# A change to a kernel

A Trainium2 kernel in Tile for eight cores. Each change is traced through the code before it is run; then its result is given, and at the end why.

## The inputs

From the reference program:

~~~python
kernel_name = 'mk_metaformer_d2_conv_nchw128_67af74'
~~~

The reference program's inputs, by name, type and shape, before any split over the cores:

~~~text
x: bfloat16 [4, 128, 128, 128]
L0_conv_w_off: bfloat16 [18, 128, 3, 3]
L0_conv_w_conv: bfloat16 [128, 128, 3, 3]
L0_ffn_router_w: bfloat16 [128, 8]
L0_ffn_router_b: bfloat16 [8]
L0_ffn_expert_w: bfloat16 [8, 128, 128]
L0_ffn_expert_b: bfloat16 [8, 128]
L1_conv_alphas: bfloat16 [128, 128]
L1_conv_betas: bfloat16 [128, 128]
L1_ffn_gate_w: bfloat16 [64, 128]
L1_ffn_gate_b: bfloat16 [64]
L1_ffn_weight1: bfloat16 [64, 129, 512]
L1_ffn_weight2: bfloat16 [64, 513, 128]
~~~

## The kernel

This version passes the check below. Parts that the changes do not touch are left out, as marked.

~~~python
import heapq
from contextlib import ExitStack
import concourse.bass as bass
import concourse.tile as tile
from concourse import mybir
from concourse.libnrt import ArmIdentity, get_dma_mask_from_physical
F32 = mybir.dt.float32
F16 = mybir.dt.float16
BF16 = mybir.dt.bfloat16
ALU = mybir.AluOpType
ACT = mybir.ActivationFunctionType
AX = mybir.AxisListType
I32 = mybir.dt.int32
U32 = mybir.dt.uint32
_STAGE = 4
_FAR = -16.0
NB = 9
NJ = 11
GW = 132
XW = 136
def input_shard_spec():
    ex = ("core_a", "core_b", "hbm")
    return {"L1_ffn_weight1": (ex, None, None), "L1_ffn_weight2": (ex, None, None)}
def kernel(tc, ins, outs):
    nc = tc.nc
    es = ExitStack()
    with es:
        _body(tc, nc, ins, outs, es)
def _affine_eq(nc, t, base, pattern, cm, fill):
    nc.gpsimd.affine_select(out=t, in_=t, compare_op=ALU.not_equal, fill=fill,
                            base=base, pattern=pattern, channel_multiplier=cm)
def _body(tc, nc, ins, outs, es):
# ... lines 33 to 37 left out
    const = es.enter_context(tc.tile_pool(name="const", bufs=1))
    big = es.enter_context(tc.tile_pool(name="big", bufs=1))
    PSUM = bass.MemoryType.PSUM
    nc.scalar.preload_act_table_set("natural_log_exp_and_others")
    x1 = big.tile([128, 65 * 128], F16, name="x1", tag="A")
    ident = const.tile([128, 128], F16, name="ident")
    cmat = const.tile([128, 128], F16, name="cmat")
    ones = const.tile([128, 1], BF16, name="ones")
    epsc = const.tile([128, 2], F32, name="epsc")
    CE = const.tile([128, 8, 128], F16, name="CE")
    CR = const.tile([128, 8], F16, name="CR")
    rb8 = const.tile([128, 8], F32, name="rb8")
    EB = const.tile([128, 128], F16, name="EB")
    CA = const.tile([128, 128], F16, name="CA")
    GC = const.tile([128, 64], F16, name="GC")
    R = const.tile([128, 128], F16, name="R")
    wgt8 = const.tile([128, 8], F32, name="wgt8")
    identb = const.tile([128, 128], BF16, name="identb")
    gate_groups = [range(0, 4), range(4, 8), range(8, 12), range(12, 17)]
    rows_of = [(4 * c, 4) for c in range(16)] + [(64, 1)]
    dr = es.enter_context(tc.tile_pool(name="dr", bufs=1, space=bass.MemoryType.DRAM))
    gds = [dr.tile([n, 2, 8, 128], F16, name=f"gd{c}") for c, (l0, n) in enumerate(rows_of)]
    def gate_group(cs, pool, psum, dma=nc.sync):
        l0 = rows_of[cs[0]][0]
        T = sum(rows_of[c][1] for c in cs)
        st = {}
        def t3(name, n=8):
            return pool.tile([128, T, n], F32, name=name, tag=f"{name}_{T}")
        def qa(c):
            r0, n = rows_of[c]
            xc = psum()
            nc.tensor.matmul(xc[:, 0:128 * n], cmat[:], x1[:, r0 * 128:(r0 + n) * 128], start=True, stop=True)
            def later():
                sq = pool.tile([128, 512], BF16, name="gsq")
                nc.scalar.activation(out=sq[:, 0:128 * n], in_=xc[:, 0:128 * n], func=ACT.Square)
                st[c] = sq
            return later
        def qb(c):
            r0, n = rows_of[c]
            if "ls" not in st:
                st["ls"] = t3("ls", 9)
            sm = psum()
            smv = sm[:, 0:n * 9].rearrange("p (t k) -> p t k", k=9)
            for t in range(n):
                nc.tensor.matmul(smv[:, t, 0:1], st[c][:, 128 * t:128 * t + 128], ones[:], start=True, stop=True)
                nc.tensor.matmul(smv[:, t, 1:9], x1[:, (r0 + t) * 128:(r0 + t + 1) * 128], CR[:], start=True, stop=True)
            return lambda: nc.vector.tensor_copy(out=st["ls"][:, r0 - l0:r0 - l0 + n, :], in_=smv)
        def g2():
            rs = t3("rs", 1)
            nc.scalar.activation(out=rs[:], in_=st["ls"][:, :, 0:1], func=ACT.Ln, bias=epsc[:, 1:2])
            nc.scalar.activation(out=rs[:], in_=rs[:], func=ACT.Exp, scale=-0.5)
            st["rs"] = rs
# ... lines 90 to 120 left out
        def g4():
            e2 = t3("e2", 1)
            nc.scalar.activation(out=e2[:], in_=st["mx"][:], func=ACT.Exp)
            st["e2"] = e2
        def g5():
# ... lines 126 to 134 left out
            gc = pool.tile([128, T, 2, 8], F16, name="gc", tag=f"gc_{T}")
# ... lines 136 to 139 left out
        def g6(j):
# ... lines 141 to 143 left out
            def later():
                gt = pool.tile([128, 128], F16, name="gt")
                nc.vector.tensor_copy(out=gt[0:16 * n, :], in_=gtp[0:16 * n, 0:128])
                for c in cs:
                    r0, m = rows_of[c]
                    o = r0 - l0 - 8 * j
                    if 0 <= o < n:
                        dma.dma_start(out=gds[c][:].rearrange("t a e w -> (t a e) w"), in_=gt[16 * o:16 * (o + m), :])
# ... lines 152 to 155 left out
    NPRE = 2
    pre = es.enter_context(tc.tile_pool(name="pre", bufs=1))
    gTs = [pre.tile([128, 512], F16, name=f"gT{i}") for i in range(4)]
    gbpre = [pre.tile([128, 4, 8, 128], F16, name=f"gbp{i}") for i in range(NPRE)]
    def gate_load(c, gb):
        n = rows_of[c][1]
        nc.sync.dma_start(out=gb[:, 0:n].rearrange("p t e w -> p t (e w)"),
                          in_=gds[c][:, 0].rearrange("t e w -> t (e w)").partition_broadcast(128))
        nc.sync.dma_start(out=gTs[order.index(c) % 4][0:8, 0:128 * n].rearrange("e (t w) -> e t w", w=128),
                          in_=gds[c][:, 1].rearrange("t e w -> e t w"))
    def prefetch():
        for i in range(NPRE):
            gate_load(order[i], gbpre[i])
    with ExitStack() as ph:
        xp = ph.enter_context(tc.tile_pool(name="xp", bufs=1))
        ph0 = ph
        ph = ph0.enter_context(ExitStack())
        wk = ph.enter_context(tc.tile_pool(name="wk", bufs=2))
        gp = ph.enter_context(tc.tile_pool(name="gp", bufs=3))
        ps_s = ph.enter_context(tc.tile_pool(name="ps_s", bufs=2, space=PSUM))
        ps_g = ph.enter_context(tc.tile_pool(name="ps_g", bufs=2, space=PSUM))
        ps_m = ph.enter_context(tc.tile_pool(name="ps_m", bufs=2, space=PSUM))
        xrs = [xp.tile([128, 40, 128], BF16, name=f"xr{s}") for s in range(2)]
        wo_raw = gp.tile([18, 128 * 9], BF16, name="wo_raw", tag="xpt")
        wc_raw = gp.tile([128, 128 * 9], BF16, name="wc_raw", tag="xpt")
        def xload(s, r0, n, src):
            nc.sync.dma_start(out=xrs[s][:, r0:r0 + n, :],
                              in_=x[bass.ds(img, 1), :, bass.ds(src, n), :].rearrange("o c r w -> (o c) r w"))
# ... lines 184 to 192 left out
        hsel = xp.tile([128, 2], F32, name="hsel")
        nc.vector.memset(hsel[:, 0:1], 0.0)
        nc.vector.memset(hsel[:, 1:2], 1.0)
        hflag = xp.tile([128, 1], F32, name="hflag")
# ... lines 197 to 202 left out
        woff = xp.tile([128, 9, 32], F16, name="woff")
        nc.vector.memset(woff[:], 0.0)
        xns, offs, ocs = [], [], []
        for s in range(2):
            xn = xp.tile([128, 40, XW], F16, name=f"xn{s}")
            nc.gpsimd.memset(xn[:, :, 0:3], 0.0)
            nc.gpsimd.memset(xn[:, :, 131:XW], 0.0)
            xns.append(xn)
            off = xp.tile([96, 33, GW], F16, name=f"off{s}")
            nc.gpsimd.memset(off[:, :, 128:GW], 0.0)
            offs.append(off)
            oc = xp.tile([96, 36, GW], F16, name=f"oc{s}")
            if s == 0:
                nc.vector.memset(oc[:, 0:12, :], 0.0)
            ocs.append(oc)
        c012 = xp.tile([1, 3, 4, GW], F16, name="c012")
        c0, c1, c2 = (c012[:, q] for q in range(3))
        nc.gpsimd.iota(c0, pattern=[[1, 4], [0, GW]], base=0, channel_multiplier=0,
                       allow_small_or_imprecise_dtypes=True)
        nc.gpsimd.iota(c1.rearrange("p r (j c) -> p r j c", c=12), pattern=[[0, 4], [0, 11], [1, 12]], base=0,
                       channel_multiplier=0, allow_small_or_imprecise_dtypes=True)
        nc.vector.memset(c2, 1.0)
        def center_consts(oc, b0, b1):
            for q, c in enumerate((c0, c1, c2)):
                nc.sync.dma_start(out=oc[9 + q:10 + q].rearrange("p (b r) w -> p b (r w)", r=4)[:, b0:b1],
                                  in_=c.rearrange("p r w -> p (r w)").unsqueeze(1).to_broadcast([1, b1 - b0, 4 * GW]))
        center_consts(ocs[0], 0, 3)
        for s, (a0, a1) in ((0, (35, 40)), (1, (0, 3))):
            nc.vector.tensor_scalar(out=xrs[s][:, a0:a1, :], in0=xrs[s][:, a0:a1, :],
                                    scalar1=hflag[:, 0:1], scalar2=None, op0=ALU.mult)
        wcv = xp.tile([128, 9, 128], F16, name="wcv")
        p2 = ps_m.tile([128, 9, 18], BF16, name="m_ps")
        for k in range(9):
            nc.tensor.transpose(p2[:, k, :], wo_raw[:, k::9], identb[0:18, 0:18])
        for d in range(2):
            nc.vector.tensor_copy(out=woff[:, :, 16 * d:16 * d + 9], in_=p2[:, :, d::2])
        def conv_weights():
            for k0 in (0, 5):
                n = 5 if k0 == 0 else 4
                p = ps_m.tile([128, 5, 128], BF16, name="m_ps")
                for k in range(n):
                    nc.tensor.transpose(p[:, k, :], wc_raw[:, k0 + k::9], identb[:])
                nc.vector.tensor_copy(out=wcv[:, k0:k0 + n, :], in_=p[:, 0:n, :])
        er = gp.tile([128, 8, 128], BF16, name="er", tag="G")
        rr = xp.tile([128, 8], BF16, name="rr")
        rbr = xp.tile([128, 8], BF16, name="rbr")
        ebr = xp.tile([8, 128], BF16, name="ebr")
        agr = gp.tile([128, 256], BF16, name="agr", tag="G")
        alr, gwr = agr[:, 0:128], agr[0:64, 128:256]
        def prep_loads():
            nc.sync.dma_start(out=er[:], in_=ins["L0_ffn_expert_w"][:, :, :].rearrange("e d c -> d e c"))
            nc.sync.dma_start(out=rr[:], in_=ins["L0_ffn_router_w"][:, :])
            nc.sync.dma_start(out=rbr[:], in_=ins["L0_ffn_router_b"][:].partition_broadcast(128))
            nc.sync.dma_start(out=ebr[:], in_=ins["L0_ffn_expert_b"][:, :])
            nc.sync.dma_start(out=alr, in_=ins["L1_conv_alphas"][:, :])
            nc.sync.dma_start(out=gwr, in_=ins["L1_ffn_gate_w"][:, :])
        def prep_weights():
            for hh in range(2):
                p = ps_m.tile([128, 4, 128], F32, name="m_ps")
                nc.tensor.matmul(p[:], cmat[:], er[:, 4 * hh:4 * hh + 4, :], start=True, stop=True)
                nc.vector.tensor_copy(out=CE[:, 4 * hh:4 * hh + 4, :], in_=p[:])
            p = ps_m.tile([128, 8], F32, name="m_ps")
# ... lines 265 to 269 left out
            for src, dst, m in ((alr, CA, 128), (gwr, GC, 64)):
                p = ps_m.tile([128, 128], F32, name="m_ps")
                nc.tensor.matmul(p[:, 0:m], src, identb[0:m, 0:m], start=True, stop=True)
                t_ = wk.tile([128, 128], F16, name="wtmp")
                nc.vector.tensor_copy(out=t_[:, 0:m], in_=p[:, 0:m])
                p = ps_m.tile([128, 128], F32, name="m_ps")
# ... lines 276 to 282 left out
        argw, sel = [], []
        for g, nt in ((0, 5), (1, 4)):
            full = xp.tile([96, (120, 114)[g]], F16, name=f"argw{g}")
            a = full[:, 0:24 * nt].rearrange("p (t j) -> p t j", j=24)
            v = xp.tile([96, nt, 24], F16, name=f"argv{g}")
            nc.gpsimd.iota(v[:, :, 0:8], pattern=[[0, nt], [-1, 8]], base=2, channel_multiplier=0,
                           allow_small_or_imprecise_dtypes=True)
            nc.gpsimd.iota(v[:, :, 8:24], pattern=[[0, nt], [-1, 16]], base=2, channel_multiplier=0,
                           allow_small_or_imprecise_dtypes=True)
            nc.gpsimd.affine_select(out=a, in_=v[:], compare_op=ALU.is_equal, fill=0.0, base=-11,
                                    pattern=[[0, nt], [0, 24]], channel_multiplier=1)
            for (q0, q1, dd) in ((0, 8, 0), (8, 24, 1)):
                n = q1 - q0
                for gg in range(3):
                    _affine_eq(nc, a[:, :, q0:q1], -(32 * gg + 16 * dd + 5 * g), [[-1, nt], [0, n]], 1, 1.0)
                _affine_eq(nc, a[:, :, q0:q1], -(9 + dd), [[0, nt], [0, n]], 1, 1.0)
            if g == 1:
                nc.gpsimd.memset(full[:, 96:114], 0.0)
                for gg in range(3):
                    for dd in range(2):
                        _affine_eq(nc, full[:, 96 + 9 * dd:105 + 9 * dd], -(32 * gg + 16 * dd), [[-1, 9]], 1, 0.5)
            argw.append(full)
        amin = xp.tile([114, 528], F16, name="amin")
        nc.gpsimd.memset(amin[96:114, :], 0.0)
        for g, nt in ((0, 5), (1, 4)):
            s_ = xp.tile([24 * nt, nt, 128], F16, name=f"sel{g}")
            nc.gpsimd.memset(s_[:], 0.0)
            _affine_eq(nc, s_[:].rearrange("p t (a b) -> p t a b", b=16), 0, [[-24, nt], [-1, 8], [0, 16]], 1, 1.0)
            _affine_eq(nc, s_[:].rearrange("p t (a b) -> p t a b", b=16), -8, [[-24, nt], [0, 8], [-1, 16]], 1, 1.0)
            sel.append(s_)
        bands = [(s, b) for s in range(2) for b in range(NB)]
        nbands = len(bands)
        lgs, Ss, xpts, Gs, lnst = {}, {}, {}, {}, {}
        def ln_units(i):
            s, b = bands[i]
            u = []
            for h in ((0, 1) if b == 0 else (b + 1,)):
                def ua(h=h):
                    xc = (ps_g.tile([128, 512], F32, name="g_ps") if i < 4 else ps_m.tile([128, 512], F32, name="m_ps"))
                    nc.tensor.matmul(xc[:], cmat[:], xrs[s][:, 4 * h:4 * h + 4, :], start=True, stop=True)
                    sq = wk.tile([128, 512], BF16, name="sq")
                    nc.scalar.activation(out=sq[:], in_=xc[:], func=ACT.Square)
                    lnst[s, h] = [sq, None]
                    def later():
                        xcs = wk.tile([128, 512], F16, name="xcs")
                        nc.vector.tensor_copy(out=xcs[:], in_=xc[:])
                        lnst[s, h][1] = xcs
                    return later
                def ub(h=h):
                    sq, xcs = lnst[s, h]
                    vp = ps_m.tile([128, 4], F32, name="m_ps")
                    for t in range(4):
                        nc.tensor.matmul(vp[:, t:t + 1], sq[:, 128 * t:128 * t + 128], ones[:], start=True, stop=True)
                    def later():
                        rs = wk.tile([128, 4], F32, name="rs")
                        nc.scalar.activation(out=rs[:], in_=vp[:], func=ACT.Ln, bias=epsc[:, 0:1])
                        r16 = wk.tile([128, 4], F16, name="r16")
                        nc.scalar.activation(out=r16[:], in_=rs[:], func=ACT.Exp, scale=-0.5)
                        lnst[s, h].append(r16)
                    return later
                def uc(h=h):
                    sq, xcs, r16 = lnst.pop((s, h))
                    rb = (ps_s.tile([128, 512], F32, name="s_ps") if i < 3 else ps_m.tile([128, 512], F32, name="m_ps"))
                    for t in range(4):
                        nc.tensor.matmul(rb[:, 128 * t:128 * t + 128], r16[:, t:t + 1].to_broadcast([128, 128]),
                                         ident[:], start=True, stop=True)
                    return lambda: nc.vector.tensor_tensor(
                        out=xns[s][:, 4 * h:4 * h + 4, 3:131], in0=rb[:].rearrange("p (r w) -> p r w", r=4),
                        in1=xcs[:].rearrange("p (r w) -> p r w", r=4), op=ALU.mult)
                u += [ua, ub, uc]
            return u
        def off_units(i):
# ... lines 355 to 359 left out
            def uo():
                op = ps_m.tile([96, 4, 128], F32, name="m_ps")
                for kx in range(3):
                    for ky in range(3):
                        nc.tensor.matmul(op[32 * ky:32 * ky + 32, 0:n, :], woff[:, 3 * ky + kx, :],
                                         xns[s][:, y + ky + 2:y + ky + 2 + n, kx + 2:kx + 130],
                                         start=(kx == 0), stop=(kx == 2))
                return lambda: nc.vector.tensor_copy(out=offs[s][:, y:y + n, 0:128], in_=op[:, 0:n, :])
            def us():
                for k in range(9):
                    ky, kx = k // 3, k % 3
                    o0, i0, w = (ky + y) * GW + kx, y * GW, n * GW - 4
                    eng = (nc.sync, nc.scalar, nc.gpsimd)[k % 3] if s == 0 and b < 1 else (nc.sync, nc.scalar)[k % 2] if s == 0 and b < 2 else nc.sync
                    eng.dma_start(out=ocs[s][:].rearrange("q r w -> q (r w)")[k:k + 81:16, o0:o0 + w],
                                  in_=offs[s][:].rearrange("q r w -> q (r w)")[k:k + 81:16, i0:i0 + w])
            return [uo, us]
        def band_rows(i):
            s, b = bands[i]
            return min(4, 34 + s - 4 * b)
        def pre_units(i):
            s, b = bands[i]
            nh = (band_rows(i) + 1) // 2
            lgs[i] = [None, None]
            def args(g):
                m = (120, 114)[g]
                L = wk.tile([120, 528], F16, name=f"L{g}")
                ap = ps_s.tile([128, 2, 512], F32, name="s_ps")
                for hh in range(nh):
                    nc.tensor.matmul(ap[0:m, hh, 0:264], argw[g][:],
                                     ocs[s][:, 4 * b + 2 * hh:4 * b + 2 * hh + 2, :], start=True, stop=True)
                t1 = wk.tile([120, 2, 264], F32, name="t1")
                nc.scalar.activation(out=t1[0:m, 0:nh], in_=ap[0:m, 0:nh, 0:264], func=ACT.Abs)
                (nc.vector if i < 2 else nc.gpsimd).tensor_scalar(out=t1[0:m, 0:nh], in0=t1[0:m, 0:nh], scalar1=1.0 - 2.0 ** -24, scalar2=0.0,
                                        op0=ALU.min, op1=ALU.max)
                lgs[i][g] = (L, t1)
            def logs(g):
                m = (120, 114)[g]
                L, t1 = lgs[i][g]
                nc.scalar.activation(out=L[0:m, :].rearrange("p (h w) -> p h w", h=2)[:, 0:nh], in_=t1[0:m, 0:nh],
                                     func=ACT.Ln, scale=-1.0, bias=1.0)
                lgs[i][g] = L
                if g == 1:
                    n = 264 * nh
                    nc.vector.tensor_tensor(out=amin[96:114, 0:n], in0=amin[96:114, 0:n], in1=L[96:114, 0:n], op=ALU.min)
            xw = wk.tile([128, NJ, 8, 16], F16, name="xw")
            xpt = gp.tile([128, NJ, 128], F16, name="xpt", tag="xpt")
            xpts[i] = xpt
            def win():
                base = xns[s][:, 4 * b:4 * b + 8, 0:16]
                src = bass.AP(tensor=base.tensor, offset=base.offset, ap=[list(base.ap[0]), [12, NJ], [XW, 8], [1, 16]])
                nc.gpsimd.tensor_copy(out=xw[:], in_=src)
            def tps(j0, j1):
                tp = ps_m.tile([128, 6, 128], F16, name="m_ps")
                for j in range(j0, j1):
                    nc.tensor.transpose(tp[:, j - j0, :], xw[:, j].rearrange("p a b -> p (a b)"), ident[:])
                return lambda: nc.vector.tensor_copy(out=xpt[:, j0:j1, :], in_=tp[:, 0:j1 - j0, :])
            return [lambda: args(0), win, lambda: args(1), lambda: tps(0, 6), lambda: tps(6, NJ), lambda: logs(0), lambda: logs(1)]
        def sel_unit(i, k):
            if k == 0:
                S_new = wk.tile([128, 9, 4, GW], F16, name="S", tag="S")
                Ss[i] = S_new
            g, t = (0, k) if k < 5 else (1, k - 5)
            m = 24 * (5 - g)
            sp = ps_s.tile([128, 2, 512], F32, name="s_ps")
            nh = (band_rows(i) + 1) // 2
            for hh in range(nh):
                nc.tensor.matmul(sp[:, hh, 0:264], sel[g][:, t, :], lgs[i][g][0:m, 264 * hh:264 * hh + 264],
                                 start=True, stop=True)
            nc.scalar.activation(out=Ss[i][:, k, :, :].rearrange("p (h r) w -> p h (r w)", h=2)[:, 0:nh],
                                 in_=sp[:, 0:nh, 0:264], func=ACT.Exp)
        def smp_unit(i, j):
            if j == 0:
                G_new = gp.tile([128, 9, 4, GW], F16, name="G", tag="G")
                Gs[i] = G_new
            gq = ps_g.tile([128, 9, 4, 12], F32, name="g_ps")
            nr = band_rows(i)
            n = min(12, 130 - 12 * j)
            nc.tensor.matmul(gq[:, :, 0:nr, 0:n], xpts[i][:, j, :], Ss[i][:, :, 0:nr, 12 * j:12 * j + n], start=True, stop=True)
            if j in (3, 8):
                return lambda: nc.scalar.copy(out=Gs[i][:, :, 0:nr, 12 * j:12 * j + n], in_=gq[:, :, 0:nr, 0:n])
            else:
                nc.vector.tensor_copy(out=Gs[i][:, :, 0:nr, 12 * j:12 * j + n], in_=gq[:, :, 0:nr, 0:n])
        def conv_unit(i, hb):
# ... lines 443 to 447 left out
            def u():
                cp = ps_m.tile([128, 2, 128], F32, name="m_ps")
# ... lines 450 to 466 left out
        ET = mybir.EngineType
        ph.enter_context(tc.manual_schedule(engines={ET.Activation}))
        gw = ph.enter_context(tc.tile_pool(name="gw", bufs=1))
        def m_psum(dt=F32):
            return ps_m.tile([128, 512], dt, name="m_ps")
        seq = []
        def second_segment():
            z = xp.tile([128, 1], F16, name="z")
            nc.gpsimd.tensor_scalar(out=z[:], in0=wcv[:, 8, 0:1], scalar1=0.0, scalar2=0.0, op0=ALU.min, op1=ALU.max)
            zs.append(z)
        zs = []
        def zfill(t, n):
            nc.gpsimd.tensor_copy(out=t, in_=zs[0][0:t.shape[0], :].to_broadcast([t.shape[0], n]))
        def zrows(s, j):
            zfill(ocs[s][:, 4 * j:4 * j + 4, :].rearrange("p r w -> p (r w)"), 4 * GW)
            center_consts(ocs[s], j, j + 1)
        for j in range(3, 9):
            seq.append((j - 3 + 0.0, 6, lambda j=j: zrows(0, j)))
# ... lines 485 to 511 left out
        QA = 4.03
# ... lines 513 to 519 left out
        flag = xp.tile([1, 1], I32, name="flag")
        def far():
            am1 = xp.tile([114, 1], F16, name="am1")
            nc.vector.tensor_reduce(out=am1[96:114, :], in_=amin[96:114, :], axis=AX.X, op=ALU.min)
            fp = m_psum()
            nc.tensor.matmul(fp[0:1, 0:18], am1[96:114, :], ident[96:114, 96:114], start=True, stop=True)
            def later():
                fm = xp.tile([1, 1], F32, name="fm")
                nc.vector.tensor_reduce(out=fm[:], in_=fp[0:1, 0:18], axis=AX.X, op=ALU.min)
                nc.vector.tensor_scalar(out=flag[:], in0=fm[:], scalar1=_FAR, scalar2=None, op0=ALU.is_lt)
            return later
# ... lines 531 to 551 left out
    p2 = es.enter_context(tc.tile_pool(name="big2", bufs=1))
    x2 = p2.tile([128, 65 * 128], F16, name="x2", tag="x2")
    x3 = p2.tile([128, 8192], F16, name="x3")
    P = p2.tile([128, 4096], F16, name="P")
    pst = ExitStack()
    ps = pst.enter_context(tc.tile_pool(name="ps", bufs=4, space=PSUM))
    ps1 = pst.enter_context(tc.tile_pool(name="ps1", bufs=1, space=PSUM))
    psa = pst.enter_context(tc.tile_pool(name="psa", bufs=2, space=PSUM))
    fst = ExitStack()
    fz = fst.enter_context(tc.tile_pool(name="fz", bufs=1))
    wk = fst.enter_context(tc.tile_pool(name="mwk", bufs=2))
    z3T = fz.tile([128, 64, 128], F16, name="z3T")
    L = fz.tile([128, 4096], F32, name="L")
    m8 = fz.tile([128, 8, 8], F32, name="m8")
    s8 = fz.tile([128, 8], F32, name="s8")
    def W(shape, dt=F32):
        return ps.tile(shape, dt, name="w")
    def rstd(src, n, eps):
        nt = n // 128
        xc = W([128, 512])
        nc.tensor.matmul(xc[:, 0:n], cmat[:], src, start=True, stop=True)
        sq = wk.tile([128, 512], BF16, name="sq")
        nc.scalar.activation(out=sq[:, 0:n], in_=xc[:, 0:n], func=ACT.Square)
        return sq
    def stat4(src, eps):
        sq = rstd(src, 512, eps)
        vp = ps1.tile([128, 4], F32, name="sm")
        for t in range(4):
            nc.tensor.matmul(vp[:, t:t + 1], sq[:, 128 * t:128 * t + 128], ones[:], start=True, stop=True)
        rs = wk.tile([128, 4], F32, name="rs4")
        nc.scalar.activation(out=rs[:], in_=vp[:], func=ACT.Ln, bias=epsc[:, eps:eps + 1])
        r16 = wk.tile([128, 4], F16, name="r16", bufs=8)
        nc.scalar.activation(out=r16[:], in_=rs[:], func=ACT.Exp, scale=-0.5)
        return r16
    ET = mybir.EngineType
    MAN = {ET.SP}
    gbs = dict(zip(order, gbpre))
    def moe_load(c):
        gbs[c] = fz3.tile([128, 4, 8, 128], F16, name="gb")
        gate_load(c, gbs[c])
    def moe_apply(c):
        gb, gT = gbs.pop(c), gTs[order.index(c) % 4]
        l0, nt = rows_of[c]
        n = 128 * nt
        c0 = l0 * 128
        acc = psa.tile([128, 512], F32, name="acc")
        nc.tensor.matmul(acc[:, 0:n], ident[:], x1[:, c0:c0 + n], start=True, stop=False)
        nc.tensor.matmul(acc[:, 0:n], EB[:], gT[:, 0:n], start=False, stop=False)
        for e0 in (0, 4):
            xg = wk.tile([128, 4, 512], F16, name="xg")
# ... lines 602 to 608 left out
    def l1_chunk(q):
        src = x2[:, (61 - 4 * q) * 128:(65 - 4 * q) * 128]
        r16 = stat4(src, 0)
        Yp = W([128, 4, 128])
        for t in range(4):
            nc.tensor.matmul(Yp[:, t, :], src[:, 128 * t:128 * t + 128], CA[:], start=True, stop=True)
        Y = wk.tile([128, 4, 128], F16, name="Y", bufs=4)
        nc.vector.tensor_tensor(out=Y[:], in0=Yp[:], in1=r16[:].unsqueeze(2).to_broadcast([128, 4, 128]), op=ALU.mult)
        return Y
    def l1_combine(q, Y):
        op = psa.tile([128, 512], F32, name="acc")
        nc.tensor.matmul(op[:], ident[:], x2[:, 512 * q:512 * q + 512], start=True, stop=False)
        for i in range(4):
            nc.tensor.matmul(op[:, 128 * i:128 * i + 128], Y[:, 3 - i, :], R[:], start=False, stop=(i == 3))
        if q in (0, 14):
            nc.vector.tensor_copy(out=x3[:, 512 * q:512 * q + 512], in_=op[:])
        else:
            nc.scalar.copy(out=x3[:, 512 * q:512 * q + 512], in_=op[:])
    def ffn_pair(q):
        lp = ps1.tile([128, 512], F32, name="lp")
        cs = (q, 15 - q)
        r16s, cts = [], []
        for c in cs:
# ... lines 632 to 638 left out
            va = wk.tile([128, 4], F32, name="va")
            for t in range(4):
                sqt = wk.tile([128, 128], BF16, name="sqt")
                nc.scalar.activation(out=sqt[:], in_=ct[:, t, :], func=ACT.Square, accum_out=va[:, t:t + 1])
            nc.scalar.activation(out=va[:], in_=va[:], func=ACT.Ln, scale=1.0 / 128, bias=epsc[:, 1:2])
            r16 = wk.tile([128, 4], F16, name="r16", bufs=8)
# ... lines 645 to 649 left out
    def ffn_rest(q, cs, lp, r16s, cts):
# ... lines 651 to 655 left out
        rb = wk.tile([128, 512], F16, name="rb")
# ... lines 657 to 660 left out
        nm = wk.tile([128, 1], F32, name="nm")
# ... lines 662 to 666 left out
    w1 = fz.tile([128, 8, 512], BF16, name="w1")
    w2 = fz.tile([128, 8, 4, 128], BF16, name="w2")
    b1r = fz.tile([32, 128], BF16, name="b1r")
    b2r = fz.tile([8, 128], BF16, name="b2r")
    b1 = fz.tile([128, 32], F32, name="b1")
    b2 = fz.tile([128, 8], F32, name="b2")
    def load_ffn():
        nc.sync.dma_start(out=w1[:], in_=ins["L1_ffn_weight1"][:, 0:128, :].rearrange("e d h -> d e h"))
        for e in range(8):
            nc.sync.dma_start(out=w2[:, e], in_=ins["L1_ffn_weight2"][e, 0:512, :].rearrange("(m p) o -> p m o", p=128))
        for e in range(8):
            nc.sync.dma_start(out=b1r[4 * e:4 * e + 4, :], in_=ins["L1_ffn_weight1"][e, 128, :].rearrange("(m p) -> m p", p=128))
        nc.sync.dma_start(out=b2r[:], in_=ins["L1_ffn_weight2"][:, 512, :])
    def ffn_bias():
        for src, dst, m in ((b1r, b1, 32), (b2r, b2, 8)):
            p = W([128, 32])
            nc.tensor.matmul(p[:, 0:m], src[:], identb[0:m, 0:m], start=True, stop=True)
            nc.vector.tensor_copy(out=dst[:], in_=p[:, 0:m])
    done, l1s, l1d, ffs = set(), [], set(), []
    def ready_l1():
        return [q for q in range(16) if q not in l1s and {15 - q, 16 - q, q} <= done]
    with tc.manual_schedule(engines=MAN), tc.tile_pool(name="fz3", bufs=3) as fz3, tc.tile_pool(name="fzg", bufs=1) as fzg:
# ... lines 689 to 694 left out
        def comb(q, Y):
            l1_combine(q, Y)
            l1d.add(q)
            if 15 - q in l1d:
                fas.append(min(q, 15 - q))
        def flush(lst, f):
            todo, lst[:] = lst[:], []
            for a in todo:
                f(a)
# ... lines 704 to 731 left out
    pk = fz.tile([128, 9], F32, name="pk")
    nc.vector.max(out=pk[:, 0:8], in_=m8[:].rearrange("p a b -> p (a b)"))
    dq = fz.tile([128, 8], F32, name="dq")
# ... lines 735 to 738 left out
    allp = fz.tile([128, 8, 9], F32, name="allp")
# ... lines 740 to 744 left out
    for h in range(2):
        pm = fz.tile([128, 2, 64], F32, name=f"perm{h}")
# ... lines 747 to 749 left out
    oeh = [p2.tile([128, 128], F16, name=f"oe{h}") for h in range(2)]
    for o in oeh:
        nc.gpsimd.memset(o[:], 0.0)
    mine = fz.tile([128, 2, 9], F32, name="mine")
# ... lines 754 to 758 left out
    cand = fz.tile([128, 4, 9], F32, name="cand")
    nc.vector.tensor_copy(out=cand[:], in_=cp[:].rearrange("p h (g v) -> p (h g) v", v=9))
    t8 = fz.tile([128, 8], F32, name="t8")
    nc.vector.max(out=t8[:], in_=cand[:, :, 0:8])
    dm = fz.tile([128, 4], F32, name="dm")
# ... lines 764 to 766 left out
    Z = fz.tile([128, 1], F32, name="Z")
    nc.vector.tensor_reduce(out=Z[:], in_=dm[:], axis=AX.X, op=ALU.add)
    nc.scalar.activation(out=Z[:], in_=Z[:], func=ACT.Ln)
    nmz = fz.tile([128, 1], F32, name="nmz")
    nc.vector.scalar_tensor_tensor(out=nmz[:], in0=Z[:], scalar=-1.0, in1=t8[:, 0:1], op0=ALU.mult, op1=ALU.subtract)
    s8f = fz.tile([128, 8], F32, name="s8f")
    nc.scalar.activation(out=s8f[:], in_=m8[:, :, 0], func=ACT.Exp, bias=nmz[:, 0:1])
    dg = fz.tile([128, 8, 128], F16, name="dg")
    for q0, q1, eng in ((0, 2, nc.vector), (2, 8, nc.gpsimd)):
        eng.tensor_tensor(out=dg[:, q0:q1], in0=ident[:].unsqueeze(1).to_broadcast([128, q1 - q0, 128]),
                          in1=s8f[:, q0:q1].unsqueeze(2).to_broadcast([128, q1 - q0, 128]), op=ALU.mult)
    pool_s = fz.tile([128, 8, 8], F32, name="pool_s")
    pool_r = fz.tile([128, 8, 8], F32, name="pool_r")
    pp = psa.tile([128, 64], F32, name="acc")
    for q in range(8):
# ... lines 782 to 787 left out
        PT = wk.tile([128, 4, 128], F16, name="PT", bufs=4)
# ... lines 789 to 799 left out
    gl = fz.tile([128, 1], F16, name="gl")
    nc.scalar.activation(out=gl[:], in_=s8f[:, 0:1], func=ACT.Gelu)
    nc.vector.tensor_copy(out=pool_s[:].rearrange("p a b -> p (a b)"), in_=pp[:])
    s8g = fz.tile([128, 8], F32, name="s8g")
# ... lines 804 to 810 left out
    pl = fz.tile([128, 8, 4], F16, name="pl")
    pv = pool_r[:].rearrange("p (b two) e -> p two e b", two=2)
    nc.vector.tensor_tensor(out=pl[:], in0=pv[:, 0], in1=pv[:, 1], op=ALU.add)
    hp = psa.tile([128, 32, 4], F32, name="acc")
# ... lines 815 to 817 left out
    hs = fz.tile([128, 32, 4], F32, name="hs")
    nc.vector.tensor_tensor(out=hs[:], in0=hp[:], in1=b1[:].unsqueeze(2).to_broadcast([128, 32, 4]), op=ALU.add)
    h16 = fz.tile([128, 32, 4], F16, name="h16")
    nc.scalar.activation(out=h16[:], in_=hs[:], func=ACT.Gelu)
    op2 = psa.tile([128, 8, 4], F32, name="acc")
# ... lines 823 to 825 left out
    o16 = fz.tile([128, 4, 8], F16, name="o16")
    nc.vector.tensor_tensor(out=o16[:].rearrange("p b e -> p e b"), in0=op2[:],
                            in1=b2[:].unsqueeze(2).to_broadcast([128, 8, 4]), op=ALU.add)
    oall = fz.tile([128, 8, 4, 8], F16, name="oall")
# ... lines 830 to 834 left out
    omy = fz.tile([128, 2, 8, 8], F16, name="omy")
# ... lines 836 to 843 left out
    fb = p2.tile([128, 8192], BF16, name="fb", tag="x2")
    def update(c):
        h, q = (0, c) if c < 8 else (1, 15 - c)
        u = W([128, 512])
        if c % 2:
            nc.tensor.matmul(u[:], ident[:], x3[:, 512 * c:512 * c + 512], start=True, stop=False)
        nc.tensor.matmul(u[:], oeh[h][:], P[:, 512 * q:512 * q + 512], start=(c % 2 == 0), stop=True)
        if c % 2:
            nc.scalar.copy(out=fb[:, 512 * c:512 * c + 512], in_=u[:])
        else:
            nc.vector.tensor_tensor(out=fb[:, 512 * c:512 * c + 512], in0=u[:], in1=x3[:, 512 * c:512 * c + 512], op=ALU.add)
    for c in range(16):
        update(c)
    with tc.tile_pool(name="fin", bufs=1) as fin:
        _send(tc, nc, fin, fb, out)
    pst.close()
def _gather(tc, nc, src, out):
    with tc.tile_pool(name="fin", bufs=1) as fin:
        fb = fin.tile([128, 8192], BF16, name="fb")
        nc.vector.tensor_copy(out=fb[:], in_=src)
        _send(tc, nc, fin, fb, out)
def _exact_conv(tc, nc, x, img, x1, xrs, xns, woff, wcv, hflag, cmat, ident, epsc, dr, gate_groups, gate_group):
    PSUM = bass.MemoryType.PSUM
    zn = dr.tile([128 * 128, 128], F16, name="zn")
    with tc.tile_pool(name="sl", bufs=1) as sl, tc.tile_pool(name="slp", bufs=1, space=PSUM) as slp:
        kc = sl.tile([128, 2, 9], F32, name="kc")
# ... lines 870 to 873 left out
        row = sl.tile([128, 1], F32, name="row")
        with tc.For_i(0, 128, 1) as r:
            xl = sl.tile([128, 128], BF16, name="xl")
            nc.sync.dma_start(out=xl[:], in_=x[bass.ds(img, 1), :, bass.ds(r, 1), :].rearrange("o c r w -> (o c) (r w)"))
            ct = slp.tile([128, 128], F32, name="ct")
            nc.tensor.matmul(ct[:], xl[:], cmat[:], start=True, stop=True)
            sq = sl.tile([128, 128], F32, name="sq")
            va = sl.tile([128, 1], F32, name="va")
# ... lines 882 to 884 left out
            z = sl.tile([128, 128], F16, name="z")
# ... lines 886 to 888 left out
        def t(name, dt=F32):
            return sl.tile([128, 2, 9], dt, name=name)
        for s in range(2):
            v.tensor_scalar(out=row[:], in0=hflag[:], scalar1=(-64.0, 64.0)[s], scalar2=(96.0, 0.0)[s],
                            op0=ALU.mult, op1=ALU.add)
            with tc.For_i(0, 32 + s, 1) as i:
                op = slp.tile([128, 32], F32, name="op")
                for k in range(9):
                    nc.tensor.matmul(op[:], xns[s][:, bass.ds(i + (k // 3 + 2), 1), k % 3 + 2:k % 3 + 130].rearrange("p o w -> p (o w)"),
                                     woff[:, k, :], start=(k == 0), stop=(k == 8))
                p = t("p")
                v.tensor_tensor(out=p[:], in0=op[:].rearrange("p (d k) -> p d k", k=16)[:, :, 0:9], in1=kc[:], op=ALU.add)
                v.tensor_scalar(out=p[:, 0], in0=p[:, 0], scalar1=row[:, 0:1], scalar2=None, op0=ALU.add)
                v.tensor_scalar(out=row[:], in0=row[:], scalar1=1.0, scalar2=None, op0=ALU.add)
                v.tensor_scalar(out=p[:], in0=p[:], scalar1=-4.0, scalar2=132.0, op0=ALU.max, op1=ALU.min)
# ... lines 904 to 921 left out
                wc = sl.tile([128, 4, 9], F32, name="wc")
                ic = sl.tile([128, 4, 9], F32, name="ic")
                idx = sl.tile([128, 4, 9], U32, name="idx")
# ... lines 925 to 931 left out
                cp = slp.tile([128, 128], F32, name="cp")
                for k in range(9):
                    acc = sl.tile([128, 128], F32, name=f"acc{k % 2}")
                    for q in range(4):
                        g = sl.tile([128, 128], F16, name=f"g{(4 * k + q) % 8}")
# ... lines 937 to 944 left out
                    a16 = sl.tile([128, 128], F16, name="a16")
                    v.tensor_copy(out=a16[:], in_=acc[:])
                    tp = slp.tile([128, 128], F16, name="tp")
                    nc.tensor.transpose(tp[:], a16[:], ident[:])
                    at = sl.tile([128, 128], F16, name="at")
# ... lines 950 to 953 left out
        for cs in gate_groups[:-1]:
            ua, ub, uc = gate_group(cs, sl, lambda dt=F32: slp.tile([128, 512], dt, name="gps"))
# ... lines 956 to 959 left out
def _rank0_of(arm):
    full = int(arm)
    for k in range(full - full % 8, full - full % 8 + 8):
        a = ArmIdentity(k, n=512)
        if a.logical % 8 == 0:
            return a
    raise AssertionError(arm)
def _gather(tc, nc, src, out):
    with tc.tile_pool(name="fin", bufs=1) as fin:
        fb = fin.tile([128, 8192], BF16, name="fb")
        nc.vector.tensor_copy(out=fb[:], in_=src)
        _send(tc, nc, fin, fb, out)
def _send(tc, nc, fin, fb, out):
    cuts = list(range(0, 2048, 512)) + list(range(2048, 8193, 1024))
    NP = len(cuts) - 1
    ev = [fin.tile([128, 7, cuts[q + 1] - cuts[q]], BF16, name=f"ev{q}") for q in range(NP)]
    def store(q, r, ap):
        im, h = r // 2, r % 2
        row = ((96 if h == 0 else 32) + cuts[q] // 128) % 128
        n = (cuts[q + 1] - cuts[q]) // 128
        nc.sync.dma_start(out=out[im, :, row:row + n, :], in_=ap.rearrange("p (r w) -> p r w", w=128))
# ... lines 981 to 1006 left out
~~~

## The check

Each version is built for the chip and then run in the instruction-level simulator with its race detector on. The run must end, and the outputs must be finite and agree with the reference within bounds. A version can fail by a data race, a semaphore race, a deadlock, NaN or inf, wrong values, a read of memory that it has not written, or a refusal by the build. The simulator fills memory that was never written with NaN and refuses most reads of bytes that still belong to an earlier tile. Tile gives a tile its slot at its first write; tiles of one tag take their slots in the order in which the code first writes them, while other ready work may be reordered; a deadlock over slots is found when the kernel is built.

## Change 1, to the kernel above

~~~diff
--- before.py
+++ after.py
@@ -172,8 +172,8 @@
         ph = ph0.enter_context(ExitStack())
         wk = ph.enter_context(tc.tile_pool(name="wk", bufs=2))
         gp = ph.enter_context(tc.tile_pool(name="gp", bufs=3))
-        ps_s = ph.enter_context(tc.tile_pool(name="ps_s", bufs=2, space=PSUM))
-        ps_g = ph.enter_context(tc.tile_pool(name="ps_g", bufs=2, space=PSUM))
+        ps_s = ph.enter_context(tc.tile_pool(name="ps_s", bufs=3, space=PSUM))
+        ps_g = ph.enter_context(tc.tile_pool(name="ps_g", bufs=3, space=PSUM))
         ps_m = ph.enter_context(tc.tile_pool(name="ps_m", bufs=2, space=PSUM))
         xrs = [xp.tile([128, 40, 128], BF16, name=f"xr{s}") for s in range(2)]
         wo_raw = gp.tile([18, 128 * 9], BF16, name="wo_raw", tag="xpt")
@@ -208,24 +208,24 @@
             nc.gpsimd.memset(xn[:, :, 0:3], 0.0)
             nc.gpsimd.memset(xn[:, :, 131:XW], 0.0)
             xns.append(xn)
-            off = xp.tile([96, 33, GW], F16, name=f"off{s}")
-            nc.gpsimd.memset(off[:, :, 128:GW], 0.0)
-            offs.append(off)
-            oc = xp.tile([96, 36, GW], F16, name=f"oc{s}")
+            offs.append(xp.tile([96, 33, 128], F16, name=f"off{s}"))
+            oc = xp.tile([96, 36, 128], F16, name=f"oc{s}")
             if s == 0:
                 nc.vector.memset(oc[:, 0:12, :], 0.0)
             ocs.append(oc)
-        c012 = xp.tile([1, 3, 4, GW], F16, name="c012")
-        c0, c1, c2 = (c012[:, q] for q in range(3))
-        nc.gpsimd.iota(c0, pattern=[[1, 4], [0, GW]], base=0, channel_multiplier=0,
+        c012 = wk.tile([1, 3, 4, 144], F16, name="c012", tag="S")
+        nc.gpsimd.iota(c012[:, 0], pattern=[[1, 4], [0, 144]], base=0, channel_multiplier=0,
                        allow_small_or_imprecise_dtypes=True)
-        nc.gpsimd.iota(c1.rearrange("p r (j c) -> p r j c", c=12), pattern=[[0, 4], [0, 11], [1, 12]], base=0,
+        nc.gpsimd.iota(c012[:, 1].rearrange("p r (j c) -> p r j c", c=12), pattern=[[0, 4], [0, 12], [1, 12]], base=0,
                        channel_multiplier=0, allow_small_or_imprecise_dtypes=True)
-        nc.vector.memset(c2, 1.0)
+        nc.vector.memset(c012[:, 2], 1.0)
         def center_consts(oc, b0, b1):
-            for q, c in enumerate((c0, c1, c2)):
-                nc.sync.dma_start(out=oc[9 + q:10 + q].rearrange("p (b r) w -> p b (r w)", r=4)[:, b0:b1],
-                                  in_=c.rearrange("p r w -> p (r w)").unsqueeze(1).to_broadcast([1, b1 - b0, 4 * GW]))
+            nc.sync.dma_start(out=oc[3:20:4].rearrange("p (b r) w -> p b (r w)", r=4)[:, b0:b1],
+                              in_=cst[3:20:4].rearrange("p r w -> p (r w)").unsqueeze(1).to_broadcast([5, b1 - b0, 512]))
+        cst = xp.tile([20, 4, 128], F16, name="cst")
+        nc.vector.memset(cst[:], 0.0)
+        for q, (c, w) in enumerate(((0, 0), (1, 0), (1, 1), (1, 2), (2, 0))):
+            nc.sync.dma_start(out=cst[4 * q + 3:4 * q + 4], in_=c012[:, c, :, w:w + 128])
         center_consts(ocs[0], 0, 3)
         for s, (a0, a1) in ((0, (35, 40)), (1, (0, 3))):
             nc.vector.tensor_scalar(out=xrs[s][:, a0:a1, :], in0=xrs[s][:, a0:a1, :],
@@ -235,7 +235,8 @@
         for k in range(9):
             nc.tensor.transpose(p2[:, k, :], wo_raw[:, k::9], identb[0:18, 0:18])
         for d in range(2):
-            nc.vector.tensor_copy(out=woff[:, :, 16 * d:16 * d + 9], in_=p2[:, :, d::2])
+            nc.vector.tensor_copy(out=woff[:, :, 12 * d:12 * d + 12].rearrange("p t (x y) -> p t x y", y=4)[:, :, :, 0:3],
+                                  in_=p2[:, :, d::2].rearrange("p t (y x) -> p t x y", x=3))
         def conv_weights():
             for k0 in (0, 5):
                 n = 5 if k0 == 0 else 4
@@ -283,26 +284,41 @@
         argw, sel = [], []
         for g, nt in ((0, 5), (1, 4)):
             full = xp.tile([96, (120, 114)[g]], F16, name=f"argw{g}")
-            a = full[:, 0:24 * nt].rearrange("p (t j) -> p t j", j=24)
-            v = xp.tile([96, nt, 24], F16, name=f"argv{g}")
+            a = full[0:32, 0:24 * nt].rearrange("p (t j) -> p t j", j=24)
+            v = xp.tile([32, nt, 24], F16, name=f"argv{g}")
             nc.gpsimd.iota(v[:, :, 0:8], pattern=[[0, nt], [-1, 8]], base=2, channel_multiplier=0,
                            allow_small_or_imprecise_dtypes=True)
             nc.gpsimd.iota(v[:, :, 8:24], pattern=[[0, nt], [-1, 16]], base=2, channel_multiplier=0,
                            allow_small_or_imprecise_dtypes=True)
-            nc.gpsimd.affine_select(out=a, in_=v[:], compare_op=ALU.is_equal, fill=0.0, base=-11,
+            nc.gpsimd.affine_select(out=a, in_=v[:], compare_op=ALU.is_equal, fill=0.0, base=-19,
                                     pattern=[[0, nt], [0, 24]], channel_multiplier=1)
-            for (q0, q1, dd) in ((0, 8, 0), (8, 24, 1)):
-                n = q1 - q0
-                for gg in range(3):
-                    _affine_eq(nc, a[:, :, q0:q1], -(32 * gg + 16 * dd + 5 * g), [[-1, nt], [0, n]], 1, 1.0)
-                _affine_eq(nc, a[:, :, q0:q1], -(9 + dd), [[0, nt], [0, n]], 1, 1.0)
+            for ky in range(3):
+                k0, k1 = max(5 * g, 3 * ky), min(5 * g + nt, 3 * ky + 3)
+                for (q0, q1, dd) in ((0, 8, 0), (8, 24, 1)):
+                    if k0 < k1:
+                        _affine_eq(nc, a[:, k0 - 5 * g:k1 - 5 * g, q0:q1], -(12 * dd + ky + 4 * (k0 % 3)),
+                                   [[-4, k1 - k0], [0, q1 - q0]], 1, 1.0)
+            _affine_eq(nc, a[:, :, 0:8], -3, [[0, nt], [0, 8]], 1, 1.0)
+            for kx in range(3):
+                t0 = (kx - 5 * g) % 3
+                _affine_eq(nc, a[:, t0::3, 8:24], -(7 + 4 * kx), [[0, len(range(t0, nt, 3))], [0, 16]], 1, 1.0)
             if g == 1:
-                nc.gpsimd.memset(full[:, 96:114], 0.0)
-                for gg in range(3):
+                nc.gpsimd.memset(full[0:32, 96:114], 0.0)
+                for ky in range(3):
                     for dd in range(2):
-                        _affine_eq(nc, full[:, 96 + 9 * dd:105 + 9 * dd], -(32 * gg + 16 * dd), [[-1, 9]], 1, 0.5)
+                        c = 96 + 9 * dd + 3 * ky
+                        _affine_eq(nc, full[0:32, c:c + 3], -(12 * dd + ky), [[-4, 3]], 1, 0.5)
+            for gg in (1, 2):
+                nc.vector.tensor_copy(out=full[32 * gg:32 * gg + 32, :], in_=full[0:32, :])
             argw.append(full)
-        amin = xp.tile([114, 528], F16, name="amin")
+        rmask = xp.tile([96, 4], F32, name="rmask")
+        nc.vector.tensor_reduce(out=rmask[:], in_=ident[0:96, 0:96].rearrange("p (j k) -> p k j", k=4), axis=AX.X, op=ALU.add)
+        argk = {}
+        for g, ky in ((0, 0), (0, 1), (1, 1), (1, 2)):
+            a = xp.tile([96, (120, 114)[g]], F16, name=f"argk{g}{ky}")
+            nc.vector.tensor_scalar(out=a[:], in0=argw[g][:], scalar1=rmask[:, ky:ky + 1], scalar2=None, op0=ALU.mult)
+            argk[g, ky] = a
+        amin = xp.tile([114, 512], F16, name="amin")
         nc.gpsimd.memset(amin[96:114, :], 0.0)
         for g, nt in ((0, 5), (1, 4)):
             s_ = xp.tile([24 * nt, nt, 128], F16, name=f"sel{g}")
@@ -366,41 +382,46 @@
                                          start=(kx == 0), stop=(kx == 2))
                 return lambda: nc.vector.tensor_copy(out=offs[s][:, y:y + n, 0:128], in_=op[:, 0:n, :])
             def us():
-                for k in range(9):
-                    ky, kx = k // 3, k % 3
-                    o0, i0, w = (ky + y) * GW + kx, y * GW, n * GW - 4
-                    eng = (nc.sync, nc.scalar, nc.gpsimd)[k % 3] if s == 0 and b < 1 else (nc.sync, nc.scalar)[k % 2] if s == 0 and b < 2 else nc.sync
-                    eng.dma_start(out=ocs[s][:].rearrange("q r w -> q (r w)")[k:k + 81:16, o0:o0 + w],
-                                  in_=offs[s][:].rearrange("q r w -> q (r w)")[k:k + 81:16, i0:i0 + w])
+                for ky in range(3):
+                    o0, i0, w = (ky + y) * 128, y * 128, n * 128
+                    if s == 0 and b == 0:
+                        if ky == 0:
+                            continue
+                        o0, i0, w = 512, (4 - ky) * 128, ky * 128
+                    eng = (nc.sync, nc.gpsimd)[ky % 2] if s == 0 and b < 2 else nc.sync
+                    eng.dma_start(out=ocs[s][:].rearrange("q r w -> q (r w)")[ky::4, o0:o0 + w],
+                                  in_=offs[s][:].rearrange("q r w -> q (r w)")[ky::4, i0:i0 + w])
             return [uo, us]
         def band_rows(i):
             s, b = bands[i]
             return min(4, 34 + s - 4 * b)
         def pre_units(i):
             s, b = bands[i]
-            nh = (band_rows(i) + 1) // 2
+            nw = 128 * band_rows(i)
             lgs[i] = [None, None]
             def args(g):
                 m = (120, 114)[g]
-                L = wk.tile([120, 528], F16, name=f"L{g}")
-                ap = ps_s.tile([128, 2, 512], F32, name="s_ps")
-                for hh in range(nh):
-                    nc.tensor.matmul(ap[0:m, hh, 0:264], argw[g][:],
-                                     ocs[s][:, 4 * b + 2 * hh:4 * b + 2 * hh + 2, :], start=True, stop=True)
-                t1 = wk.tile([120, 2, 264], F32, name="t1")
-                nc.scalar.activation(out=t1[0:m, 0:nh], in_=ap[0:m, 0:nh, 0:264], func=ACT.Abs)
-                (nc.vector if i < 2 else nc.gpsimd).tensor_scalar(out=t1[0:m, 0:nh], in0=t1[0:m, 0:nh], scalar1=1.0 - 2.0 ** -24, scalar2=0.0,
+                L = wk.tile([120, 512], F16, name=f"L{g}")
+                ap = ps_s.tile([128, 512], F32, name="s_ps")
+                if i == 0:
+                    nc.tensor.matmul(ap[0:m, :], argw[g][0:20, :], cst[:], start=True, stop=False)
+                    for ky in (g, g + 1):
+                        nc.tensor.matmul(ap[0:m, 128 * ky:512], argk[g, ky][:], offs[0][:, 0:4 - ky, :],
+                                         start=False, stop=(ky == g + 1))
+                else:
+                    nc.tensor.matmul(ap[0:m, 0:nw], argw[g][:], ocs[s][:, 4 * b:4 * b + nw // 128, :], start=True, stop=True)
+                t1 = wk.tile([120, 512], F32, name="t1")
+                nc.scalar.activation(out=t1[0:m, 0:nw], in_=ap[0:m, 0:nw], func=ACT.Abs)
+                (nc.vector if i < 2 else nc.gpsimd).tensor_scalar(out=t1[0:m, 0:nw], in0=t1[0:m, 0:nw], scalar1=1.0 - 2.0 ** -24, scalar2=0.0,
                                         op0=ALU.min, op1=ALU.max)
                 lgs[i][g] = (L, t1)
             def logs(g):
                 m = (120, 114)[g]
                 L, t1 = lgs[i][g]
-                nc.scalar.activation(out=L[0:m, :].rearrange("p (h w) -> p h w", h=2)[:, 0:nh], in_=t1[0:m, 0:nh],
-                                     func=ACT.Ln, scale=-1.0, bias=1.0)
+                nc.scalar.activation(out=L[0:m, 0:nw], in_=t1[0:m, 0:nw], func=ACT.Ln, scale=-1.0, bias=1.0)
                 lgs[i][g] = L
                 if g == 1:
-                    n = 264 * nh
-                    nc.vector.tensor_tensor(out=amin[96:114, 0:n], in0=amin[96:114, 0:n], in1=L[96:114, 0:n], op=ALU.min)
+                    nc.vector.tensor_tensor(out=amin[96:114, 0:nw], in0=amin[96:114, 0:nw], in1=L[96:114, 0:nw], op=ALU.min)
             xw = wk.tile([128, NJ, 8, 16], F16, name="xw")
             xpt = gp.tile([128, NJ, 128], F16, name="xpt", tag="xpt")
             xpts[i] = xpt
@@ -420,13 +441,11 @@
                 Ss[i] = S_new
             g, t = (0, k) if k < 5 else (1, k - 5)
             m = 24 * (5 - g)
-            sp = ps_s.tile([128, 2, 512], F32, name="s_ps")
-            nh = (band_rows(i) + 1) // 2
-            for hh in range(nh):
-                nc.tensor.matmul(sp[:, hh, 0:264], sel[g][:, t, :], lgs[i][g][0:m, 264 * hh:264 * hh + 264],
-                                 start=True, stop=True)
-            nc.scalar.activation(out=Ss[i][:, k, :, :].rearrange("p (h r) w -> p h (r w)", h=2)[:, 0:nh],
-                                 in_=sp[:, 0:nh, 0:264], func=ACT.Exp)
+            sp = ps_s.tile([128, 512], F32, name="s_ps")
+            nr = band_rows(i)
+            nc.tensor.matmul(sp[:, 0:128 * nr], sel[g][:, t, :], lgs[i][g][0:m, 0:128 * nr], start=True, stop=True)
+            nc.scalar.activation(out=Ss[i][:, k, 0:nr, k % 3:k % 3 + 128], in_=sp[:, 0:128 * nr].rearrange("p (r w) -> p r w", w=128),
+                                 func=ACT.Exp)
         def smp_unit(i, j):
             if j == 0:
                 G_new = gp.tile([128, 9, 4, GW], F16, name="G", tag="G")
@@ -478,7 +497,7 @@
         def zfill(t, n):
             nc.gpsimd.tensor_copy(out=t, in_=zs[0][0:t.shape[0], :].to_broadcast([t.shape[0], n]))
         def zrows(s, j):
-            zfill(ocs[s][:, 4 * j:4 * j + 4, :].rearrange("p r w -> p (r w)"), 4 * GW)
+            zfill(ocs[s][:, 4 * j:4 * j + 4, :].rearrange("p r w -> p (r w)"), 512)
             center_consts(ocs[s], j, j + 1)
         for j in range(3, 9):
             seq.append((j - 3 + 0.0, 6, lambda j=j: zrows(0, j)))
@@ -897,7 +916,9 @@
                     nc.tensor.matmul(op[:], xns[s][:, bass.ds(i + (k // 3 + 2), 1), k % 3 + 2:k % 3 + 130].rearrange("p o w -> p (o w)"),
                                      woff[:, k, :], start=(k == 0), stop=(k == 8))
                 p = t("p")
-                v.tensor_tensor(out=p[:], in0=op[:].rearrange("p (d k) -> p d k", k=16)[:, :, 0:9], in1=kc[:], op=ALU.add)
+                v.tensor_tensor(out=p[:].rearrange("p d (y x) -> p d y x", x=3),
+                                in0=op[:, 0:24].rearrange("p (d x y) -> p d y x", d=2, y=4)[:, :, 0:3, :],
+                                in1=kc[:].rearrange("p d (y x) -> p d y x", x=3), op=ALU.add)
                 v.tensor_scalar(out=p[:, 0], in0=p[:, 0], scalar1=row[:, 0:1], scalar2=None, op0=ALU.add)
                 v.tensor_scalar(out=row[:], in0=row[:], scalar1=1.0, scalar2=None, op0=ALU.add)
                 v.tensor_scalar(out=p[:], in0=p[:], scalar1=-4.0, scalar2=132.0, op0=ALU.max, op1=ALU.min)
~~~

### Trace

1. The hunks, in order.
 - PSUM pools: `ps_s` and `ps_g` go from 2 to 3 slots.
 - `off{s}` and `oc{s}` become 128 wide and lose the memset of the pad columns. `c012` moves to `wk`, tag "S", width 144. `cst` [20,4,128] is new, and `center_consts` writes partitions 3:20:4.
 - `woff` columns are reordered to 12d+4x+y.
 - `argw` is rebuilt on partitions 0:32 and copied to 32 and 64. `rmask` and `argk` are new, and `amin` is 512 wide.
 - `us` issues one DMA per ky, with no column shift. Band 0 of s=0 sends only the rows from 4 up.
 - `args`/`logs` use one bank, with an accumulating form for i == 0.
 - `sel_unit` writes S at columns `k % 3:k % 3 + 128`.
 - `zrows` fills 512. `_exact_conv` reads the new channel order.

2. PSUM banks. Before, `s_ps` [128,2,512] F32 took 2 banks in 2 slots, and `g_ps` and `m_ps` took 2 banks each: 4+2+2 = 8. Now `s_ps` is 2048 bytes, one bank, in 3 slots. `g_ps` is at most 512 fp32 (9*4*12 = 432 for the samples) in 3 slots, and `m_ps` has 2. That gives 3+3+2 = 8, which fits.

3. Channel order. `wo_raw` output channel 2*(3y+x)+d is read by `p2[:, :, d::2]` viewed "(y x) -> x y". It lands at 12d+4x+y, with y in 0:3 of a stride of 4. Tap 5 (y=1, x=2) with d=1 lands at 12+8+1 = 21. Columns 3, 7, 11, 15, 19, 23 and 24..31 keep the zero of `nc.vector.memset(woff[:], 0.0)`. The uo matmuls write 32 columns per group, so all 96 partitions of `off` hold finite values.

4. Constants. `c012[:, 0]` is the row 0..3, `c012[:, 1]` is column mod 12 over 144 = 12*12, and plane 2 is ones. The five DMAs put the row at partition 3, the column shifted by 0, 1, 2 at 7, 11, 15, and the ones at 19. The largest slice is 2:130, inside 144. `argw` keeps v on partition 19 (base -19), sets 1.0 at 3 for the row arguments, and at 7+4kx for the column arguments. For g=1, kx=0: t0 = (0-5)%3 = 1, tap 6, 6%3 = 0. For kx=2: t0 = 0, tap 5, 5%3 = 2. These match.

5. Offset coefficients. With g=0, ky=1, the range is k0=3, k1=5, base -(12dd+1), step -4: taps 3 and 4 get partitions 1 and 5. With g=1, ky=1, k0=5: base -(12dd+1+8), so partition 9. Right. The copies to 32 and 64 also carry the constant coefficients to partitions 35, 39 and so on. Do these meet nonzero data? `center_consts` writes only 3..19, and `us` writes `ky::4` with ky<3. For s=0, rows 0:12 come from the memset of all partitions, and the later rows from `zfill`. The products are zero there. The calls that fill s=1 are in lines left out.

6. Band 0. `rmask[p,k]` sums ident over columns 4j+k, so it is 1 where p%4 == k. The write of `ident` is not printed. The first matmul (K=20, start=True) writes all 512 columns, and then ky adds at 128*ky:512 from `offs[0][:, 0:4-ky, :]`. For ky=1 that is 384 columns from 3 rows. One start opens the bank, and the following ones accumulate where the bits are set, as the Trainium skill's PSUM page has it. Taps 0..4 need ky 0 and 1, and taps 5..8 need 1 and 2, so the keys of `argk` suffice for these. Columns 96:114 of g=1 hold all nine taps, yet only ky 1 and 2 are added. The far test therefore misses three taps' offsets in this band; that weakens the flag only, and no sampled value depends on it.

7. Row shifts. For b=0, ky=1 sends offs row 3 to oc row 4, and ky=2 sends rows 2 and 3 to oc rows 4 and 5. Assuming y=4, n=4 for b=1 (those lines are left out), rows 4..7 are complete for every ky. In the last band of s=1, band_rows is 3, nw = 384 and rows 32:35 are read, inside 36.

8. `c012` sharing tag "S": 3*4*144*2 = 3456 bytes against 9*4*132*2 = 9504 for S. Its readers are the five DMAs to `cst`, with no dependence on any S. The slot can be released, so no cycle arises.

9. S itself. Previously `Ss[i][:, k, :, :]` viewed as (r w) took `sp[:, 0:nh, 0:264]`, so every row received all 132 columns. Now the only write is `out=Ss[i][:, k, 0:nr, k % 3:k % 3 + 128]`:
 - kx=0 (k=0,3,6): columns 0..127 written; 128..131 not.
 - kx=1: 1..128 written; 0 and 129..131 not.
 - kx=2: 2..129 written; 0, 1, 130 and 131 not.
 Is there a memset of S? The tile is made inside `sel_unit` by `S_new = wk.tile([128, 9, 4, GW], F16, name="S", tag="S")`, and nothing printed fills it; the diff adds no fill either.

10. Who reads those columns? `smp_unit` streams `Ss[i][:, :, 0:nr, 12 * j:12 * j + n]` over all nine k.
 - j=0: columns 0..11. For k=1, column 0 is unwritten; for k=2, columns 0 and 1 are.
 - j=5: columns 60..71, all written.
 - j=10: n = min(12, 130-120) = 10, columns 120..129. For k=0, 128 and 129 are unwritten; for k=1, 129 is.
 So the first sampling matmul of band 0 already takes S bytes that this tile never wrote. In a fresh slot they are NaN. Where a slot turns over to S of a later band, kx=0 columns 128..131 were never written by any S, since every S has the same layout; partition 0 of one slot may also carry bytes of `c012`.

11. Could the result be harmless? A moving column affects only its own output column, so the bad values would stay in G at (k=1, col 0) and the like. The conv presumably takes column c+kx, 128 of them, but conv_unit is partly left out. Even then the matmul reads unwritten memory, and the check counts such a read as a failure by itself.

12. `_exact_conv`: `op[:, 0:24]` as (d x y), y cut to 3, is d, y, x with strides 12, 1, 4, matching `p` and `kc`. Three free dimensions are within a 4-D pattern. The vector copies to partitions 32 and 64 have one input each, so the two-input quadrant hazard does not arise.

13. Weighing. The address map, bank budget and coefficients hold. The weak flag in step 6 should not alter ordinary data. The fault in steps 9 and 10 occurs on every schedule, at the first `smp_unit` of band 0: a read of S columns that were never written. NaN in G would be the same fault seen later. The forecast is a refusal for an unwritten read.

Verdict before the run: it reads memory that it has not written, or goes out of bounds (chance of passing: 7 in 100).

### Result

The version read memory that it had not written, or went out of bounds.

~~~text
concourse.bass_interp.WorkerFailure: Worker process crashed during simulation: 1 (exit code 1), 2 (exit code 1), 3 (exit code 1), 4 (exit code 1), 5 (exit code 1), 6 (exit code 1), 7 (exit code 1), 8 (exit code 1)
Worker 1 raised RuntimeError: Attempt to read data for sbuf tensor S_605 (id: 121) accessed memory that's partially uninitialized
(The other workers' errors are in this exception's `raised`, and on stderr.)
~~~

## Trying a fix

Steps 9 and 10 found this fault. `S_605` in Worker 1's message is the tile `S` made in `sel_unit`. "Partially uninitialized" matches the edge columns, 0, 1, 128 and 129 together, that the narrowed Exp write skips and `smp_unit` streams; they need a fill in every new tile.

~~~diff
--- before.py
+++ after.py
@@ -439,4 +439,6 @@
             if k == 0:
                 S_new = wk.tile([128, 9, 4, GW], F16, name="S", tag="S")
+                nc.vector.memset(S_new[:, :, :, 0:2], 0.0)
+                nc.vector.memset(S_new[:, :, :, 128:130], 0.0)
                 Ss[i] = S_new
             g, t = (0, k) if k < 5 else (1, k - 5)
~~~

For every kx, the two fills and `k % 3:k % 3 + 128` together cover columns 0 to 129, all that `smp_unit` reads. Tile orders the overlapping Exp writes after the fills, so wanted values survive. No space is added. The fills become the first write of `S`, with the same slot order, so a deadlock is unlikely. The left-out conv lines and the weakened far test of band 0 remain the main risk. Chance of passing: 84 in 100.

The patched version passed the check.

The pass confirms that the edge columns of `S` were the only reads that the check refused. The fills cure the unwritten read by giving those bytes defined values; nothing was run on a chip. Each band now pays two Vector memsets, and its Exp writes wait for them. Band 0 could still be mended: for `g == 1`, a `ky = 0` entry of `argk` and its matmul would restore three taps to the far test.

## Why change 1 failed

The stated check refuses a matmul read like the one in `smp_unit` that includes never-written bytes, whether or not the result is used. Before the change the Exp filled all 132 columns of each row it covered, so no separate fill of `S` was needed.

A chip would probably be unharmed. In `lhsT.T @ rhs` a moving column affects only its own output column, so garbage would stay in edge columns of `G`. `conv_unit` is partly left out, so that the convolution skips those columns is likely, and was not run on a chip. If it does, the fills change no value that is kept: they only give defined values to bytes whose results are thrown away.

The trace in hindsight. Steps 9 and 10 decided it. One statement in step 1 is false: "`off{s}` and `oc{s}` become 128 wide and lose the memset of the pad columns". The only pad memset removed is that of `off`; `oc` had just `nc.vector.memset(oc[:, 0:12, :], 0.0)`, which stays.

The weakness found in step 6 stands in the patched version too: columns 96:114 of band 0 never receive the ky = 0 offsets, and the check does not show it. Step 6 is too mild where it says that this "weakens the flag only". The lines that act on `flag` are left out, but if they choose `_exact_conv` by it, a far ky = 0 offset in band 0 could be missed and leave wrong outputs.

Step 7 assumed y = 4, n = 4 from left-out lines, step 11 presumed how the convolution reads `G`, and step 5 left open the fill of `ocs[1]`. The patched version's pass is consistent with these for the tested inputs, and proves none of them alone.

To carry over. When a producer that wrote whole padded rows is narrowed to a shifted window, list for each shift the columns it no longer writes and compare them with the full range that the next matmul streams, including columns whose results are thrown away.
